# A change to a kernel

A Trainium2 kernel in raw Bass. Each change is traced through the code before it is run; then its result is given, and at the end why.

## The inputs

The reference program's inputs, by name, type and shape:

~~~text
x: float32 [6250, 128]
src: int32 [100000]
dst: int32 [100000]
edge_attr_16: float32 [100000, 16]
edge_type_8: int32 [100000]
edge_weight1: float32 [100000, 1]
L0_gnn_W_l: float32 [128, 128]
L0_gnn_b_l: float32 [128]
L0_gnn_W_r: float32 [128, 128]
L1_gnn_weight: float32 [8, 128, 128]
L1_gnn_bias: float32 [128]
L2_gnn_W: float32 [5, 256, 256]
L2_gnn_w_ih: float32 [768, 256]
L2_gnn_w_hh: float32 [768, 256]
L2_gnn_b_ih: float32 [768]
L2_gnn_b_hh: float32 [768]
L2_gnn_l0_w: float32 [256, 384]
L2_gnn_l0_b: float32 [256]
L2_gnn_l1_w: float32 [128, 256]
L2_gnn_l1_b: float32 [128]
L3_gnn_eW1: float32 [272, 128]
L3_gnn_eb1: float32 [128]
L3_gnn_eW2: float32 [128, 128]
L3_gnn_eb2: float32 [128]
L3_gnn_nW1: float32 [256, 128]
L3_gnn_nb1: float32 [128]
L3_gnn_nW2: float32 [128, 128]
L3_gnn_nb2: float32 [128]
~~~

## The kernel

This version passes the check below. Parts that the changes do not touch are left out, as marked.

~~~python
from contextlib import ExitStack
import concourse.bass as bass
from concourse import mybir
F32 = mybir.dt.float32
I32 = mybir.dt.int32
ALU = mybir.AluOpType
ACT = mybir.ActivationFunctionType
AX = mybir.AxisListType
D = 128
LANES = 125
TILES = 50
NODES = LANES * TILES
PAIRS = TILES // 2
PAIR = 2 * LANES
EDGE_COLS = 800
RELS = 8
ATTR = 16
HALF = 4
RING = 8
G_HALVES = 4
G_RING = G_HALVES * HALF
SLOT = 128
CHUNKS = -(-((LANES * EDGE_COLS + TILES * (SLOT - 1)) // SLOT) // (8 * HALF)) * 8 * HALF
TURNS = CHUNKS // G_RING
DEEP = 8
FETCH = 4
# ... lines 27 to 29 left out
REC2 = 2 + ATTR
STATE = 2 * D
# ... lines 32 to 34 left out
class Steps:
    def __init__(self, eng, sem, start=0):
        self.eng, self.sem, self.done = eng, sem, start
    def __call__(self, ins):
        ins.then_inc(self.sem, 1)
        self.done = self.done + 1
        self.eng.wait_ge(self.sem, self.done)
def semaphores(nc, c):
# ... lines 43 to 46 left out
    def sem(name):
        made.append(nc.alloc_semaphore(name))
        return made[-1]
    c.callback(clear)
    return sem
def tables(nc, c):
    def dram(name, shape, dt=F32):
        return nc.dram_tensor(f"{name}_table", shape, dt, kind="Internal").ap()
# ... lines 55 to 60 stand in the diff
        rel=dram("rel", (NODES * RELS, D)),
        state=dram("state", (NODES, STATE)),
        xcol=dram("xcol", (NODES, D)),
    )
def constants(nc, K):
    with ExitStack() as c:
        sem = semaphores(nc, c)
# ... lines 68 to 72 left out
        def _(pool):
            pool.iota(iota_i[:], pattern=[[1, 128]], base=0, channel_multiplier=0).then_inc(made, 1)
            pool.iota(chunk_i[:], pattern=[[1, TILE_COLS]], base=0, channel_multiplier=TILE_COLS).then_inc(made, 1)
# ... lines 76 to 79 left out
            pool.affine_select(out=K["ident"][:], in_=K["ident"][:], compare_op=ALU.not_equal, fill=1.0,
                               base=0, pattern=[[-1, 128]], channel_multiplier=1).then_inc(made, 1)
            pool.affine_select(out=K["before"][:], in_=K["ones"][:], compare_op=ALU.is_gt, fill=0.0,
                               base=0, pattern=[[1, 128]], channel_multiplier=-1).then_inc(made, 1)
        @block.vector
        def _(dve):
            dve.wait_ge(made, 2)
            dve.tensor_copy(K["iota_row"][:], iota_i[:]).then_inc(cast, 1)
            dve.tensor_copy(K["chunk_no"][:], chunk_i[:]).then_inc(cast, 1)
def sort_edges(nc, K, T, scattered, src, dst, edge_attr, edge_type, edge_weight):
    with ExitStack() as c:
        def sb(name, shape, dt=F32):
# ... lines 92 to 97 stand in the diff
        bucket = sb("bucket", [L, C])
        lane = [sb("dst_lane", [L, C]), sb("src_lane", [L, C])]
# ... lines 100 to 109 stand in the diff
        chunks = sb("chunks", [128, TILES])
        chunks_end = sb("chunks_end", [128, TILES])
        base = sb("base", [L, TILES])
        over = sb("over", [128, TILE_COLS, TILES])
        tile_f = sb("tile_f", [128, TILE_COLS])
        tile_i = [sb("tile1_i", [128, TILE_COLS], I32), sb("tile2_i", [128, TILE_COLS], I32)]
# ... lines 116 to 122 stand in the diff
        step_s = sem("dve_step")
        hist_done, counted = sem("hist_done"), sem("counted")
        tile_done, tile_out = sem("tile_done"), sem("tile_out")
# ... lines 126 to 131 stand in the diff
        def _(sp):
            for t, a in ((key_i[0], dst), (key_i[1], src)):
# ... lines 134 to 140 stand in the diff
            sp.wait_ge(filled, 4)
            slots2 = T["slots2"].rearrange("(p e q) w -> p e (q w)", p=128, e=8)
            for e in range(8):
                sp.dma_start(slots2[:, e, :], fill2[:].rearrange("p q w -> p (q w)")).then_inc(filled_rows, 16)
            for k in range(2):
# ... lines 146 to 152 stand in the diff
            pool.wait_ge(filled, 1)
            pool.memset(K["rec"][:, :, 1:2], -1.0).then_inc(filled, 1)
            pool.memset(fill2[:], 0.0).then_inc(filled, 1)
# ... lines 156 to 203 stand in the diff
                pe.wait_ge(hist_done, k + 1)
                pe.matmul(count_ps[0:L, 0, 0:TILES], K["before"][0:L, 0:L], hist[:], start=True, stop=True)
                pe.matmul(count_ps[:, 1, 0:TILES], K["ones"][0:L, :], hist[:], start=True, stop=True)\
                    .then_inc(counted, 1)
        @block.vector
        def _(dve):
            step = Steps(dve, step_s)
            step(dve.memset(ones_c[:], 1.0))
# ... lines 212 to 218 stand in the diff
                step(dve.tensor_scalar(tmp_i[:], key[k][:], 1.0 / TILES, -0.49, ALU.mult, ALU.add))
                step(dve.tensor_copy(lane[k][:], tmp_i[:]))
                step(dve.scalar_tensor_tensor(bucket[:], lane[k][:], -float(TILES), key[k][:], ALU.mult, ALU.add))
                step(dve.tensor_single_scalar(tmp[:], bucket[:], 0.0, ALU.is_lt))
                step(dve.tensor_tensor(lane[k][:], lane[k][:], tmp[:], ALU.subtract))
                step(dve.scalar_tensor_tensor(bucket[:], tmp[:], float(TILES), bucket[:], ALU.mult, ALU.add))
# ... lines 225 to 227 left out
                at = step.done
                with dve.Fori(0, TILES) as t:
                    step.done = at + t
                    step(dve.tensor_scalar(tmp[:], bucket[:], K["iota_row"][0:L, bass.ds(t, 1)], 0.0,
                                           ALU.is_equal, ALU.add, accum_out=hist[:, bass.ds(t, 1)]))
# ... lines 233 to 239 left out
                step(dve.tensor_tensor(total[:], chunks_end[:], chunks[:], ALU.subtract))
                step(dve.tensor_scalar(total[:], total[:], float(SLOT), -1.0, ALU.mult, ALU.add))
                step(dve.tensor_tensor(base[:], total[0:L, :], count_ps[0:L, 0, 0:TILES], ALU.add))
                step(dve.tensor_tensor(
                    over[:], chunks_end[:, None, :].to_broadcast([128, TILE_COLS, TILES]),
                    K["chunk_no"][:, :, None].to_broadcast([128, TILE_COLS, TILES]), ALU.is_le))
# ... lines 246 to 269 stand in the diff
        block = c.enter_context(nc.Block())
        @block.sync
        def _(sp):
            sp.dma_start(K["rec"][:, 0:CHUNKS, :].rearrange("p q w -> p (q w)"),
                         T["slots1"].rearrange("(p q) w -> p (q w)", p=128)).then_inc(loaded, 16)
# ... lines 275 to 278 left out
class GatherSems:
    def __init__(self, make, row_in, name):
        self.name = name
        def sem(n):
            return make(f"{name}_{n}")
        self.idx_staged = sem("idx_staged")
        self.issued = sem("issued")
# ... lines 286 to 295 left out
def gather_sum(nc, K, S, rnd, table, word, width, by_row=False, weighted=False, count=False):
    NPS = 4
    onehot, rows, idx = K["onehot"], K["rows"], K["idx"]
# ... lines 299 to 301 left out
    with ExitStack() as c:
# ... lines 303 to 316 left out
        def _(pool):
            with pool.Fori(0, TURNS) as i:
                for r in range(G_RING):
                    if r % HALF == 0:
                        pool.wait_ge(S.idx_staged, (rnd * TURNS + i) * G_HALVES + (r // HALF + 1))
                        pool.sem_inc(S.issued, 1)
                    pool.indirect_dma_start(
                        out=rows[:, r, 0:width], out_offset=None, in_=table,
                        in_offset=bass.IndirectOffsetOnAxis(ap=idx[:, r:r + 1], axis=0)).then_inc(S.row_in[r // HALF], 16)
        @block.tensor
        def _(pe):
            pe.sem_inc(S.summed, G_RING)
            with pe.Fori(0, TURNS) as i:
                for r in range(G_RING):
                    if r % HALF == 0:
                        pe.wait_ge(S.onehot, rnd * (TURNS * G_HALVES + 1) + i * G_HALVES + (r // HALF + 1))
                        pe.wait_ge(S.row_in[r // HALF], (rnd * TURNS + i) * (16 * HALF) + 16 * HALF)
# ... lines 334 to 347 left out
        def _(dve):
# ... lines 349 to 352 left out
                        ins = dve.tensor_scalar(onehot[:, h, k, :], K["iota_row"][:, 0:LANES], slot[:, 1:2],
                                                slot[:, 3:4], ALU.is_equal, ALU.mult)
                else:
                    ins = dve.tensor_tensor(onehot[:, h], K["iota_row"][:, None, 0:LANES].to_broadcast([128, HALF, LANES]),
                                            rec[:, bass.ds(chunk, HALF), 1:2].to_broadcast([128, HALF, LANES]),
                                            ALU.is_equal)
# ... lines 359 to 364 left out
            dve.wait_ge(S.zeroed, rnd + (2 if count else 1))
# ... lines 366 to 391 left out
ROWS_A, ROWS_B = 0, TILES * D
# ... lines 393 to 417 left out
    def sb(n, shape, dt=F32):
        return c.enter_context(nc.sbuf_tensor(f"{name}_{n}", shape, dt))
    make = semaphores(nc, c)
    def sem(n):
        return make(f"{name}_{n}")
# ... lines 423 to 425 left out
def layer0_nodes(nc, K, T, x, w_l, b_l, w_r, rel_weight):
    c, sb, sem, bank = phase(nc, "l0")
    with c:
# ... lines 429 to 435 left out
        norm = Norm(sb, sem)
# ... lines 437 to 440 left out
        staged = sem("staged")
# ... lines 442 to 467 left out
        def _(pool):
            def stage(g):
                pool.tensor_copy(xs[:], xrows[:, bass.ds(g * 2, 2), :]).then_inc(staged, 1)
                pool.tensor_copy(aggs[:], agg[:, bass.ds(g * PAIR, PAIR)]).then_inc(staged, 1)
# ... lines 472 to 546 left out
        def _(dve):
# ... lines 548 to 550 left out
            at = step.done
# ... lines 552 to 576 left out
def layer1_nodes(nc, K, T, bias):
    c, sb, sem, bank = phase(nc, "l1")
    with c:
        bias_all = sb("bias_all", [LANES, D])
        y, x2 = sb("y", [LANES, 2, D]), sb("x2", [LANES, 2, D])
        norm = Norm(sb, sem)
# ... lines 583 to 585 left out
        tr_ok, tr_free = sem("tr_ok"), sem("tr_free")
        block = c.enter_context(nc.Block())
        sums = rows_of(K["agg"], ROWS_A)
        rows = rows_of(K["state"], ROWS_B)
# ... lines 590 to 616 left out
        def _(dve):
# ... lines 618 to 620 left out
            with dve.Fori(0, PAIRS) as g:
                step.done = g * (2 + LN_STEPS) + 1
                pair = bass.ds(g * 2, 2)
# ... lines 624 to 630 left out
def first_state(nc, K, T):
    c, sb, sem, bank = phase(nc, "fs")
    with c:
# ... lines 634 to 636 left out
        rows = rows_of(K["state"], ROWS_B)
        @block.sync
        def _(sp):
            state = T["state"].rearrange("(p t) w -> p t w", p=LANES)
# ... lines 641 to 648 left out
        def _(dve):
            dve.memset(zeros[:], 0.0).then_inc(cleared, 1)
            dve.wait_ge(stored, 16 * 7)
            dve.memset(K["state"][:, NODES:2 * NODES], 0.0).then_inc(cleared, 1)
def gated_weights(nc, K, w_ih, w_hh, b_ih, b_hh, l0_w, l1_w):
    c, sb, sem, bank = phase(nc, "gw")
    with c:
# ... lines 656 to 666 left out
        loaded, tr_ok, tr_used = sem("loaded"), sem("tr_ok"), sem("tr_used")
# ... lines 668 to 676 left out
        def _(pe):
            pe.wait_ge(loaded, 16 * 6)
            for n, (src, _) in enumerate(jobs):
                if n >= 2:
                    pe.wait_ge(tr_used, n - 1)
                pe.transpose(tr[n % 2][:, 0:128], src, K["ident"][:]).then_inc(tr_ok, 1)
        @block.scalar
        def _(act):
            for n, (_, dst) in enumerate(jobs):
                act.wait_ge(tr_ok, n + 1)
                act.copy(dst, tr[n % 2][:, 0:128]).then_inc(tr_used, 1)
# ... lines 688 to 693 left out
class WeightSems:
    def __init__(self, make):
        def sem(n):
            return make(f"cw_{n}")
        self.loaded, self.tr_ok, self.wt_ok, self.prod_ok = sem("loaded"), sem("tr_ok"), sem("wt_ok"), sem("prod_ok")
def combined_weight(nc, K, S, rnd, w):
    c, sb, sem, bank = phase(nc, "cw")
    with c:
# ... lines 702 to 712 left out
        def _(pe):
            pe.wait_ge(S.loaded, rnd * 16 + 16)
# ... lines 715 to 718 left out
            last.then_inc(S.tr_ok, 1)
            pe.wait_ge(S.wt_ok, rnd + 1)
# ... lines 721 to 727 left out
        def _(act):
            act.wait_ge(S.tr_ok, rnd + 1)
            act.copy(wt[:].rearrange("p m s -> p (m s)"), tr[:]).then_inc(S.wt_ok, 1)
            act.wait_ge(S.prod_ok, rnd + 1)
# ... lines 732 to 734 left out
        def _(dve):
            dve.wait_ge(S.prod_ok, rnd + 1)
            for s in range(2):
                dve.tensor_copy(K["w_comb"][:, s, N3:GATES], prod[2 * s + 1][:, 0:N3])
class GateSems:
    def __init__(self, make):
        def sem(n):
            return make(f"gru_{n}")
        self.r_ps, self.z_ps, self.n_ps, self.h_ps = sem("r_ps"), sem("z_ps"), sem("n_ps"), sem("h_ps")
# ... lines 744 to 756 stand in the diff
        w_comb, w_hh = K["w_comb"], K["w_hh_t"]
        base = rnd * PAIRS
        credit = rnd * (PAIRS + 1)
        def half(b, s):
            return b[:, s * PAIR:(s + 1) * PAIR]
        @block.tensor
        def _(pe):
            def gates(g, first):
                cols = bass.ds(g * PAIR, PAIR)
# ... lines 766 to 774 left out
                if not first:
                    pe.wait_ge(S.r_ok, base + g)
                product(r_b, 0, True, True).then_inc(S.r_ps, 1)
                if not first:
                    pe.wait_ge(S.t_ok, base + g)
                product(h_b, 2, False, True).then_inc(S.h_ps, 1)
                if not first:
                    pe.wait_ge(S.u_ok, base + g)
                product(n_b, 2, True, False).then_inc(S.n_ps, 1)
                if not first:
                    pe.wait_ge(S.z_ok, base + g)
                product(z_b, 1, True, True).then_inc(S.z_ps, 1)
            def rows(g):
                pe.wait_ge(S.new_ok, base + g + 1)
                pe.wait_ge(S.row_ok, credit + g + 1)
# ... lines 790 to 793 left out
                last.then_inc(S.tr_ok, 1)
            pe.sem_inc(S.tr_ok, 1)
# ... lines 796 to 801 left out
        def _(act):
            def gate(g):
                act.wait_ge(S.r_ps, base + g + 1)
                act.activation(gr[:, 0, :], half(r_b, 0), ACT.Sigmoid, bias=K["b_rz"][:, 0:1])
                act.activation(gr[:, 1, :], half(r_b, 1), ACT.Sigmoid, bias=K["b_rz"][:, 1:2]).then_inc(S.r_ok, 1)
                act.wait_ge(S.z_ps, base + g + 1)
                act.activation(gz[:, 0, :], half(z_b, 0), ACT.Sigmoid, bias=K["b_rz"][:, 2:3])
                act.activation(gz[:, 1, :], half(z_b, 1), ACT.Sigmoid, bias=K["b_rz"][:, 3:4]).then_inc(S.z_ok, 1)
                act.wait_ge(S.u_ok, base + g + 1)
                act.activation(ng[:, 0, :], u[:, 0, :], ACT.Tanh, bias=K["b_n"][:, 0, 0:1])
                act.activation(ng[:, 1, :], u[:, 1, :], ACT.Tanh, bias=K["b_n"][:, 0, 1:2]).then_inc(S.n_ok, 1)
            def rows(g):
                act.wait_ge(S.tr_ok, credit + g + 2)
                act.wait_ge(S.row_free, credit + g + 1)
                act.copy(row[:].rearrange("p j w -> p (j w)"), tr[0:LANES, :]).then_inc(S.row_ok, 1)
            act.sem_inc(S.row_ok, 1)
            gate(0)
            with act.Fori(0, PAIRS - 1) as g:
                act.wait_ge(S.new_ok, base + g + 1)
                gate(g + 1)
                rows(g)
            rows(PAIRS - 1)
        @block.vector
# ... lines 825 to 832 stand in the diff
                    last = dve.scalar_tensor_tensor(u[:, s, :], half(h_b, s), K["b_n"][:, 1, s:s + 1], gr[:, s, :],
                                                    ALU.add, ALU.mult)
                step(last)
                dve.sem_inc(S.t_ok, 1)
                dve.wait_ge(S.n_ps, base + g + 1)
                step(dve.tensor_tensor(u[:], u[:], n_b[:, 0:2 * PAIR].rearrange("p (s n) -> p s n", s=2), ALU.add))
# ... lines 839 to 858 stand in the diff
                sp.wait_ge(S.row_ok, credit + g + 2)
                sp.dma_start(table[:, bass.ds(g * 2, 2), :], row[:]).then_inc(S.stored, 16)
                sp.wait_ge(S.stored, (base + g) * 16 + 16)
                sp.sem_inc(S.row_free, 1)
def layer2_nodes(nc, K, T, l0_b, l1_b, e_w1, e_b1):
    c, sb, sem, bank = phase(nc, "l2")
    with c:
# ... lines 866 to 872 left out
        norm = Norm(sb, sem)
        xt_ps, hid_ps, y_ps, x3t_ps, proj_ps = (bank(n) for n in ("xt_ps", "hid_ps", "y_ps", "x3t_ps", "proj_ps"))
        loaded, staged, step_s = sem("loaded"), sem("staged"), sem("step")
# ... lines 876 to 880 left out
        rows, source_rows = rows_of(K["agg"], ROWS_A), rows_of(K["agg"], ROWS_B)
        state = transposed(K["state"], 2)
        LOADED = 16 * 6
        @block.sync
        def _(sp):
            sp.dma_start(rows, T["x2"].rearrange("(p t) f -> p t f", p=LANES)).then_inc(loaded, 16)
# ... lines 887 to 900 left out
        def _(pool):
            def stage(g):
                pool.tensor_copy(xs[:], rows[:, bass.ds(g * 2, 2), :]).then_inc(staged, 1)
# ... lines 904 to 906 left out
            with pool.Fori(0, PAIRS - 1) as g:
# ... lines 908 to 910 left out
                pool.tensor_copy(rows[:, bass.ds(g * 2, 2), :], x3[:]).then_inc(x3_kept, 1)
            pool.wait_ge(x3_ok, PAIRS)
            pool.tensor_copy(rows[:, TILES - 2:TILES, :], x3[:]).then_inc(x3_kept, 1)
        @block.tensor
        def _(pe):
            def front(g):
                pe.wait_ge(staged, g + 1)
# ... lines 918 to 1006 left out
def edge_mlp(nc, K, T, row_in, e_w1, e_w2, e_b2):
    c, sb, sem, bank = phase(nc, "l3")
    with c:
# ... lines 1010 to 1025 left out
        idx_ok, issued, onehot_ok = sem("idx_ok"), sem("issued"), sem("onehot_ok")
        tr_ps_ok, tr_ok = sem("tr_ps_ok"), sem("tr_ok")
# ... lines 1028 to 1049 left out
        def wait_slots(eng, i, off):
            turn = off // DEEP if i is None else i + off // DEEP
            eng.wait_ge(slots_in[off % DEEP], turn * 16 + 16)
        @block.sync
        def _(sp):
# ... lines 1055 to 1060 left out
            table = T["slots2"].rearrange("(p q) w -> p q w", p=128)
# ... lines 1062 to 1072 left out
        def _(pool):
            with pool.Fori(0, HALVES // FETCH) as i:
                for q in range(FETCH):
                    pool.wait_ge(idx_ok, i * FETCH + (q + 1))
                    pool.sem_inc(issued, 1)
                    for k in range(HALF):
                        r = q * HALF + k
                        pool.indirect_dma_start(
                            out=gathered[:, q, k * D:(k + 1) * D], out_offset=None, in_=T["xcol"],
                            in_offset=bass.IndirectOffsetOnAxis(ap=idx[:, r:r + 1], axis=0)).then_inc(row_in[q], 16)
        @block.tensor
        def _(pe):
            def step(i, off):
                if exists(i, off + 1):
                    q = (off + 1) % DEEP
                    wait_half(pe, onehot_ok, i, off + 1)
                    wait_half(pe, tr_ok, i, off)
                    for k in range(HALF):
                        pe.transpose(onehot_ps[0:LANES, k * SLOT:(k + 1) * SLOT], onehot[:, q, k, :], K["ident"][:])
                    pe.transpose(slots_ps[0:HALF * REC2, 0:SLOT], slots[:, q].rearrange("p k w -> p (k w)"), K["ident"][:])\
                        .then_inc(tr_ps_ok, 1)
                if exists(i, off):
                    tiles = tiles_of(nc, pe, K["tile2"], number(i, off))
                    wait_half(pe, tr_ok, i, off)
                    wait_half(pe, pre1_ok, i, off - 1)
                    pe.matmul(hid_ps[:], slots_t[:, off % 2, :], w_attr[:], start=True, stop=False)
                    for k, tile in enumerate(tiles):
                        last = pe.matmul(hid_ps[:, k * D:(k + 1) * D],
                                         onehot_t[:, off % 2, k * SLOT:(k + 1) * SLOT],
                                         source_rows[:, bass.ds(tile, 1), :].rearrange("p a f -> p (a f)"),
                                         start=False, stop=(k == HALF - 1))
                    last.then_inc(hid_ps_ok, 1)
                if exists(i, off - 1):
                    wait_half(pe, hid_ok, i, off - 1)
                    wait_half(pe, hid_t_ok, i, off - 2)
                    for k in range(HALF):
                        last = pe.transpose(hid_t_ps[:, k * SLOT:(k + 1) * SLOT],
                                            hid[:, (off - 1) % 2, k * D:(k + 1) * D], K["ident"][:])
                    last.then_inc(hid_t_ps_ok, 1)
                if exists(i, off - 2):
                    wait_half(pe, hid_t_ok, i, off - 2)
                    wait_half(pe, pre2_ok, i, off - 3)
                    for k in range(HALF):
                        last = pe.matmul(msg_ps[:, k * D:(k + 1) * D],
                                         hid_t[:, off % 2, k * SLOT:(k + 1) * SLOT], w2[:], start=True, stop=True)
                    last.then_inc(msg_ps_ok, 1)
                if exists(i, off - 3):
                    wait_half(pe, msg_ok, i, off - 3)
                    if i is not None or off - 4 >= 0:
                        pe.wait_ge(added, number(i, off - 3) * HALF)
                    for k in range(HALF):
                        last = pe.matmul(sum_ps[:, k * LANES:(k + 1) * LANES],
                                         msg[:, (off - 3) % 2, k * D:(k + 1) * D], onehot[:, (off - 3) % DEEP, k, :],
                                         start=True, stop=True)
                    last.then_inc(sum_ok, 1)
# ... lines 1128 to 1131 left out
            def step(i, off):
                if exists(i, off + 1):
                    b = (off + 1) % 2
                    wait_half(act, tr_ps_ok, i, off + 1)
                    wait_half(act, hid_ps_ok, i, off - 1)
                    act.copy(onehot_t[:, b, :], onehot_ps[0:LANES, :])
                    act.copy(slots_t[:, b, :], slots_ps[0:HALF * REC2, 0:SLOT]).then_inc(tr_ok, 1)
                if exists(i, off - 1):
                    wait_half(act, hid_t_ps_ok, i, off - 1)
                    wait_half(act, msg_ps_ok, i, off - 3)
                    act.copy(hid_t[:, (off - 1) % 2, :], hid_t_ps[:]).then_inc(hid_t_ok, 1)
                if exists(i, off):
                    wait_half(act, pre1_ok, i, off)
                    wait_half(act, hid_t_ps_ok, i, off - 2)
                    act.activation(hid[:, off % 2, :], pre1[:], ACT.Silu).then_inc(hid_ok, 1)
                if exists(i, off + 3):
                    q = (off + 3) % FETCH
                    wait_slots(act, i, off + 3)
                    wait_half(act, pre1_ok, i, off - 1)
                    act.copy(idx[:, q * HALF:(q + 1) * HALF], slots[:, (off + 3) % DEEP, :, 0]).then_inc(idx_ok, 1)
                if exists(i, off - 2):
                    wait_half(act, pre2_ok, i, off - 2)
                    wait_half(act, sum_ok, i, off - 4)
                    act.activation(msg[:, off % 2, :], pre2[:], ACT.Silu).then_inc(msg_ok, 1)
            run(act, step)
        @block.vector
        def _(dve):
            def step(i, off):
                tiles = tiles_of(nc, dve, K["tile2"], number(i, off - 3)) if exists(i, off - 3) else []
                if exists(i, off + 2):
                    q = (off + 2) % DEEP
                    wait_slots(dve, i, off + 2)
                    wait_half(dve, sum_ok, i, off + 2 - DEEP)
                    dve.tensor_tensor(onehot[:, q], K["iota_row"][:, None, 0:LANES].to_broadcast([128, HALF, LANES]),
                                      slots[:, q, :, 1:2].to_broadcast([128, HALF, LANES]), ALU.is_equal)\
                        .then_inc(onehot_ok, 1)
                if exists(i, off):
                    wait_half(dve, hid_ps_ok, i, off)
                    turn = off // FETCH if i is None else i * (DEEP // FETCH) + off // FETCH
                    dve.wait_ge(row_in[off % FETCH], turn * (16 * HALF) + 16 * HALF)
                    wait_half(dve, hid_ok, i, off - 1)
                    dve.tensor_tensor(pre1[:], hid_ps[:], gathered[:, off % FETCH, :], ALU.add).then_inc(pre1_ok, 1)
                if exists(i, off - 2):
                    wait_half(dve, msg_ps_ok, i, off - 2)
                    wait_half(dve, msg_ok, i, off - 3)
                    dve.tensor_tensor(pre2[:].rearrange("p (k f) -> p k f", k=HALF),
                                      msg_ps[:].rearrange("p (k f) -> p k f", k=HALF),
                                      b2[:, None, :].to_broadcast([128, HALF, D]), ALU.add).then_inc(pre2_ok, 1)
                if exists(i, off - 3):
                    wait_half(dve, sum_ok, i, off - 3)
                    for k, tile in enumerate(tiles):
                        if i is not None or (off - 3) * HALF + k > 0:
                            dve.wait_ge(added, number(i, off - 3) * HALF + k)
                        a = sums[:, bass.ds(tile * LANES, LANES)]
                        dve.tensor_tensor(a, a, sum_ps[:, k * LANES:(k + 1) * LANES], ALU.add).then_inc(added, 1)
# ... lines 1187 to 1191 left out
def layer3_nodes(nc, K, T, n_w1, n_b1, n_w2, n_b2, out):
    c, sb, sem, bank = phase(nc, "l4")
    with c:
# ... lines 1195 to 1202 left out
        PARTS = 5
        xt_ps, hid_ps, y_ps = bank("xt_ps"), bank("hid_ps"), bank("y_ps")
        loaded, staged, step_s = sem("loaded"), sem("staged"), sem("step")
        xt_ps_ok, xt_ok, hid_ps_ok, hid_ok, y_ps_ok, y_used = (
            sem("xt_ps_ok"), sem("xt_ok"), sem("hid_ps_ok"), sem("hid_ok"), sem("y_ps_ok"), sem("y_used"))
        var_ok, std_ok, part_ok, stored, passed = (sem("var_ok"), sem("std_ok"), sem("part_ok"), sem("stored"),
                                                   sem("passed"))
        block = c.enter_context(nc.Block())
        rows = rows_of(K["agg"], ROWS_A)
        sums = K["state"]
        @block.sync
        def _(sp):
# ... lines 1215 to 1219 left out
            for q in range(PARTS):
                t = slice(q * TILES // PARTS, (q + 1) * TILES // PARTS)
                sp.wait_ge(part_ok, q + 1)
                sp.dma_start(out.rearrange("(p t) f -> p t f", p=LANES)[:, t, :], rows[:, t, :]).then_inc(stored, 16)
            sp.wait_ge(stored, 16 * PARTS)
        @block.gpsimd
        def _(pool):
            pool.sem_inc(y_kept, 1)
            pool.tensor_copy(xs[:], rows[:, 0:2, :]).then_inc(staged, 1)
            with pool.Fori(0, PAIRS - 1) as g:
                pool.wait_ge(hid_ps_ok, g + 1)
                pool.tensor_copy(xs[:], rows[:, bass.ds(g * 2 + 2, 2), :]).then_inc(staged, 1)
                pool.wait_ge(y_ok, g + 1)
                pool.tensor_copy(rows[:, bass.ds(g * 2, 2), :], y[:]).then_inc(y_kept, 1)
            pool.wait_ge(y_ok, PAIRS)
            pool.tensor_copy(rows[:, TILES - 2:TILES, :], y[:]).then_inc(y_kept, 1)
        @block.tensor
        def _(pe):
            def front(g):
                pe.wait_ge(staged, g + 1)
# ... lines 1240 to 1261 left out
        def _(act):
            act.wait_ge(loaded, 80)
            act.sem_inc(hid_ok, 1)
            with act.Fori(0, PAIRS) as g:
                act.wait_ge(xt_ps_ok, g + 1)
                act.copy(xt[:], xt_ps[:, 0:PAIR]).then_inc(xt_ok, 1)
                act.wait_ge(hid_ps_ok, g + 1)
                act.wait_ge(y_ps_ok, g + 1)
                act.activation(hid[:], hid_ps[:, 0:PAIR], ACT.Silu, bias=b1[:]).then_inc(hid_ok, 1)
# ... lines 1271 to 1273 left out
        def _(dve):
# ... lines 1275 to 1277 left out
            with dve.Fori(0, PAIRS) as g:
# ... lines 1279 to 1289 left out
                dve.sem_inc(passed, 1)
# ... lines 1291 to 1294 left out
            dve.wait_ge(var_kept, PAIRS)
            dve.wait_ge(y_kept, PAIRS + 1)
# ... lines 1297 to 1305 left out
def gnn(nc, x, src, dst, edge_attr_16, edge_type_8, edge_weight1, L0_gnn_W_l, L0_gnn_b_l, L0_gnn_W_r,
# ... lines 1307 to 1309 left out
    with ExitStack() as c:
        K = {}
        def buffers(*specs):
            for name, shape, *dt in specs:
                K[name] = c.enter_context(nc.sbuf_tensor(name, shape, *(dt or [F32])))
        T = tables(nc, c)
        buffers(("ident", [128, 128]), ("iota_row", [128, 128]), ("ones", [128, 128]), ("before", [128, 128]),
                ("chunk_no", [128, TILE_COLS]), ("eps", [128, 1]), ("rec", [128, PAD_CHUNKS, REC1]),
                ("tile1", [1, CHUNKS], I32), ("tile2", [1, CHUNKS], I32))
# ... lines 1319 to 1325 stand in the diff
            def scoped(*specs):
                for name, shape, *dt in specs:
                    K[name] = g.enter_context(nc.sbuf_tensor(name, shape, *(dt or [F32])))
            scoped(("onehot", [128, G_HALVES, HALF, LANES]), ("rows", [128, G_RING, STATE]),
                   ("idx", [128, G_RING], I32))
            with ExitStack() as q:
                K["cnt"] = q.enter_context(nc.sbuf_tensor("cnt", [LANES, TILES], F32))
                gather_sum(nc, K, GatherSems(semaphores(nc, q), sems("g0_row_in", G_HALVES), "g0"), 0, x, 0, D, count=True)
                layer0_nodes(nc, K, T, x, L0_gnn_W_l, L0_gnn_b_l, L0_gnn_W_r, L1_gnn_weight)
            with ExitStack() as q:
                gather_sum(nc, K, GatherSems(semaphores(nc, q), sems("g1_row_in", G_HALVES), "g1"), 0, T["rel"], 2, D, by_row=True, weighted=True)
                layer1_nodes(nc, K, T, L1_gnn_bias)
                first_state(nc, K, T)
            scoped(("w_ih_t", [128, 2, GATES]), ("w_hh_t", [128, 2, GATES]), ("w_comb", [128, 2, GATES]),
# ... lines 1340 to 1350 stand in the diff
_INS = ["x", "src", "dst", "edge_attr_16", "edge_type_8", "edge_weight1", "L0_gnn_W_l", "L0_gnn_b_l", "L0_gnn_W_r",
        "L1_gnn_weight", "L1_gnn_bias", "L2_gnn_W", "L2_gnn_w_ih", "L2_gnn_w_hh", "L2_gnn_b_ih", "L2_gnn_b_hh",
        "L2_gnn_l0_w", "L2_gnn_l0_b", "L2_gnn_l1_w", "L2_gnn_l1_b", "L3_gnn_eW1", "L3_gnn_eb1", "L3_gnn_eW2",
        "L3_gnn_eb2", "L3_gnn_nW1", "L3_gnn_nb1", "L3_gnn_nW2", "L3_gnn_nb2"]
_OUTS = [((NODES, D), "float32")]
# ... lines 1356 to 1366 left out
    for i, (shape, dtype) in enumerate(_OUTS):
# ... lines 1368 to 1373 left out
~~~

## The check

Each version is built for the chip and then run in the instruction-level simulator with its race detector on. The run must end, and the outputs must be finite and agree with the reference within bounds. A version can fail by a data race, a semaphore race, a deadlock, NaN or inf, wrong values, a read of memory that it has not written, or a refusal by the build. The simulator fills memory that was never written with NaN and refuses most reads of bytes that still belong to an earlier tile.

## Change 1, to the kernel above

~~~diff
--- before.py
+++ after.py
@@ -55,6 +55,8 @@
     return dict(
         slots1=dram("slots1", (SLOT * CHUNKS, REC1)),
         slots2=dram("slots2", (SLOT * CHUNKS, REC2)),
+        edges2=dram("edges2", (LANES * EDGE_COLS, REC2)),
+        rows2=dram("rows2", (LANES * EDGE_COLS,), I32),
         tile_of_chunk1=dram("tile_of_chunk1", (SLOT * TILE_COLS,), I32),
         tile_of_chunk2=dram("tile_of_chunk2", (SLOT * TILE_COLS,), I32),
         x2=dram("x2", (NODES, D)),
@@ -92,6 +94,7 @@
             return c.enter_context(nc.sbuf_tensor(name, shape, dt))
         sem = semaphores(nc, c)
         L, C = LANES, EDGE_COLS
+        PARTS = 4
         key_i = [sb("dst_i", [L, C], I32), sb("src_i", [L, C], I32)]
         type_i = sb("type_i", [L, C], I32)
         key = [sb("dst_f", [L, C]), sb("src_f", [L, C])]
@@ -100,10 +103,13 @@
         row = [sb("dst_row", [L, C]), sb("src_row", [L, C])]
         tmp = sb("tmp", [L, C])
         tmp_i = sb("tmp_i", [L, C], I32)
+        rank, slot_i = sb("rank", [L, C]), sb("slot_i", [L, C], I32)
         ones_c = sb("ones_c", [L, C])
         norm = sb("norm", [L, C])
         rel_row = sb("rel_row", [L, C])
-        attr = sb("attr", [L, C * ATTR])
+        rec2 = sb("rec2", [L, C, REC2])
+        attr = sb("attr", [L, C // PARTS, ATTR])
+        rows2_i = sb("rows2_i", [L, C], I32)
         hist = sb("hist", [L, TILES])
         total = sb("total", [128, TILES])
         total_i = sb("total_i", [128, TILES], I32)
@@ -116,7 +122,6 @@
         fill2 = sb("fill2", [128, CHUNKS // 8, REC2])
         row_stage = sb("row_stage", [L, RING], I32)
         rec1_stage = sb("rec1_stage", [L, RING, REC1])
-        rec2_stage = sb("rec2_stage", [L, RING, REC2])
         count_ps = c.enter_context(nc.psum_tensor("count_ps", [128, 2, 256], F32))
         keys_in, rest_in = sem("keys_in"), sem("rest_in")
         filled, filled_rows = sem("filled"), sem("filled_rows")
@@ -126,6 +131,7 @@
         rows_done = sem("rows_done")
         staged, stage_step = sem("staged"), sem("stage_step")
         issued, passed = sem("issued"), sem("passed")
+        attr_in, attr_used, rec2_ok, rec2_out = sem("attr_in"), sem("attr_used"), sem("rec2_ok"), sem("rec2_out")
         block = c.enter_context(nc.Block())
         SC_TURNS = EDGE_COLS // RING
         @block.sync
@@ -134,7 +140,11 @@
                 sp.dma_start(t[:], a.rearrange("(p c) -> p c", p=L)).then_inc(keys_in, 16)
             sp.dma_start(type_i[:], edge_type.rearrange("(p c) -> p c", p=L)).then_inc(rest_in, 16)
             sp.dma_start(norm[:], edge_weight.rearrange("(p c) o -> p (c o)", p=L)).then_inc(rest_in, 16)
-            sp.dma_start(attr[:], edge_attr.rearrange("(p c) k -> p (c k)", p=L)).then_inc(rest_in, 16)
+            for q in range(PARTS):
+                if q > 0:
+                    sp.wait_ge(attr_used, q)
+                sp.dma_start(attr[:], edge_attr.rearrange("(p c) k -> p c k", p=L)
+                             [:, q * C // PARTS:(q + 1) * C // PARTS, :]).then_inc(attr_in, 16)
             sp.wait_ge(filled, 2)
             sp.dma_start(T["slots1"].rearrange("(p q) w -> p (q w)", p=128),
                          K["rec"][:, 0:CHUNKS, :].rearrange("p q w -> p (q w)")).then_inc(filled_rows, 16)
@@ -146,7 +156,11 @@
                 sp.wait_ge(tile_done, k + 1)
                 sp.dma_start(T[f"tile_of_chunk{k + 1}"].rearrange("(p j) -> p j", p=128), tile_i[k][:])\
                     .then_inc(tile_out, 16)
+            sp.wait_ge(rec2_ok, PARTS + 3)
+            sp.dma_start(T["edges2"].rearrange("(p c) w -> p c w", p=L), rec2[:]).then_inc(rec2_out, 16)
+            sp.dma_start(T["rows2"].rearrange("(p c) -> p c", p=L), rows2_i[:]).then_inc(rec2_out, 16)
             sp.wait_ge(tile_out, 32)
+            sp.wait_ge(rec2_out, 32)
         @block.gpsimd
         def _(pool):
             pool.memset(K["rec"][:], 0.0).then_inc(filled, 1)
@@ -156,48 +170,41 @@
             pool.wait_ge(filled, 3)
             pool.memset(fill2[:, :, 1:2], -1.0).then_inc(filled, 1)
             pool.wait_ge(filled_rows, 16 * 9)
-            for k, (table, stage) in enumerate(((T["slots1"], rec1_stage), (T["slots2"], rec2_stage))):
-                with pool.Fori(0, SC_TURNS) as i:
-                    for r in range(RING):
-                        if r % HALF == 0:
-                            pool.wait_ge(staged, i * 2 + (k * SC_TURNS * 2 + r // HALF + 1))
-                            pool.sem_inc(issued, 1)
-                        pool.indirect_dma_start(
-                            out=table, out_offset=bass.IndirectOffsetOnAxis(ap=row_stage[:, r:r + 1], axis=0),
-                            in_=stage[:, r, :], in_offset=None).then_inc(scattered[k][r], 16)
-            for k in range(2):
+            with pool.Fori(0, SC_TURNS) as i:
                 for r in range(RING):
-                    pool.wait_ge(scattered[k][r], 16 * SC_TURNS)
+                    if r % HALF == 0:
+                        pool.wait_ge(staged, i * 2 + (r // HALF + 1))
+                        pool.sem_inc(issued, 1)
+                    pool.indirect_dma_start(
+                        out=T["slots1"], out_offset=bass.IndirectOffsetOnAxis(ap=row_stage[:, r:r + 1], axis=0),
+                        in_=rec1_stage[:, r, :], in_offset=None).then_inc(scattered[r // HALF], 16)
+            for h in range(2):
+                pool.wait_ge(scattered[h], 16 * HALF * SC_TURNS)
         @block.scalar
         def _(act):
-            def stage(k, i, h, first):
+            def stage(i, h, first):
                 s = slice(h * HALF, h * HALF + HALF)
                 cols = bass.ds(i * RING + h * HALF, HALF)
-                if first and k == 1:
-                    for r in range(h * HALF, h * HALF + HALF):
-                        act.wait_ge(scattered[0][r], 16 * SC_TURNS)
                 if not first:
-                    for r in range(h * HALF, h * HALF + HALF):
-                        act.wait_ge(scattered[k][r], i * 16)
-                act.copy(row_stage[:, s], row[k][:, cols]).then_inc(stage_step, 1)
-                if k == 0:
-                    for w, t in enumerate((key[1], lane[0], rel_row)):
-                        act.copy(rec1_stage[:, s, w], t[:, cols]).then_inc(stage_step, 1)
-                    act.copy(rec1_stage[:, s, 3], norm[:, cols]).then_inc(staged, 1)
-                else:
-                    for w, t in enumerate((key[0], lane[1])):
-                        act.copy(rec2_stage[:, s, w], t[:, cols]).then_inc(stage_step, 1)
-                    act.copy(rec2_stage[:, s, 2:REC2],
-                             attr[:, bass.ds((i * RING + h * HALF) * ATTR, HALF * ATTR)]
-                             .rearrange("p (c k) -> p c k", k=ATTR)).then_inc(staged, 1)
-            act.wait_ge(rest_in, 48)
-            for k in range(2):
-                act.wait_ge(rows_done, k + 1)
-                for h in range(2):
-                    stage(k, 0, h, True)
-                with act.Fori(1, SC_TURNS) as i:
+                    act.wait_ge(scattered[h], i * (16 * HALF))
+                act.copy(row_stage[:, s], row[0][:, cols]).then_inc(stage_step, 1)
+                for w, t in enumerate((key[1], lane[0], rel_row)):
+                    act.copy(rec1_stage[:, s, w], t[:, cols]).then_inc(stage_step, 1)
+                act.copy(rec1_stage[:, s, 3], norm[:, cols]).then_inc(staged, 1)
+            for q in range(PARTS):
+                act.wait_ge(attr_in, 16 * (q + 1))
+                act.copy(rec2[:, q * C // PARTS:(q + 1) * C // PARTS, 2:REC2], attr[:]).then_inc(attr_used, 1)
+            act.sem_inc(rec2_ok, PARTS)
+            act.wait_ge(rest_in, 32)
+            act.wait_ge(rows_done, 1)
+            for h in range(2):
+                stage(0, h, True)
+            for q in range(PARTS):
+                act.wait_ge(rows_done, q + 1)
+                act.sem_inc(passed, 1)
+                with act.Fori(max(1, q * SC_TURNS // PARTS), (q + 1) * SC_TURNS // PARTS) as i:
                     for h in range(2):
-                        stage(k, i, h, False)
+                        stage(i, h, False)
         @block.tensor
         def _(pe):
             for k in range(2):
@@ -212,7 +219,7 @@
             dve.wait_ge(keys_in, 32)
             step(dve.tensor_copy(key[0][:], key_i[0][:]))
             step(dve.tensor_copy(key[1][:], key_i[1][:]))
-            dve.wait_ge(rest_in, 48)
+            dve.wait_ge(rest_in, 32)
             step(dve.tensor_copy(tmp[:], type_i[:]))
             step(dve.scalar_tensor_tensor(rel_row[:], key[1][:], float(RELS), tmp[:], ALU.mult, ALU.add))
             for k in range(2):
@@ -246,24 +253,31 @@
                 step(dve.tensor_reduce(tile_f[:], over[:], AX.X, ALU.add))
                 step(dve.tensor_single_scalar(tile_i[k][:], tile_f[:], float(TILES - 1), ALU.min))
                 dve.sem_inc(tile_done, 1)
-                at = step.done
-                with dve.Fori(0, TILES) as t:
-                    step.done = at + t * 3
-                    step(dve.tensor_scalar(tmp[:], bucket[:], K["iota_row"][0:L, bass.ds(t, 1)], None, ALU.is_equal))
-                    step(dve.tensor_tensor_scan(norm_free(key_i[0]), ones_c[:], tmp[:],
-                                                base[:, bass.ds(t, 1)], ALU.mult, ALU.add))
-                    dve.sem_inc(passed, 1)
-                    step(dve.copy_predicated(row[k][:], tmp[:].bitcast(I32), norm_free(key_i[0])))
-                step.done = at + TILES * 3
-                step(dve.tensor_copy(tmp_i[:], row[k][:]))
-                step(dve.tensor_scalar(key_i[0][:], tmp_i[:], 7, None, ALU.arith_shift_right))
-                step(dve.tensor_scalar(tmp_i[:], tmp_i[:], SLOT - 1, None, ALU.bitwise_and))
-                step(dve.tensor_copy(bucket[:], key_i[0][:]))
-                step(dve.tensor_copy(tmp[:], tmp_i[:]))
-                step(dve.scalar_tensor_tensor(row[k][:], tmp[:], float(CHUNKS), bucket[:], ALU.mult, ALU.add))
-                dve.sem_inc(rows_done, 1)
-def norm_free(t):
-    return t[:].bitcast(F32)
+                parts = PARTS if k == 0 else 1
+                for q in range(parts):
+                    cols = slice(q * C // parts, (q + 1) * C // parts)
+                    at = step.done
+                    with dve.Fori(0, TILES) as t:
+                        step.done = at + t * 4
+                        step(dve.tensor_scalar(tmp[:, cols], bucket[:, cols], K["iota_row"][0:L, bass.ds(t, 1)],
+                                               None, ALU.is_equal))
+                        step(dve.tensor_tensor_scan(rank[:, cols], ones_c[:, cols], tmp[:, cols],
+                                                    base[:, bass.ds(t, 1)], ALU.mult, ALU.add))
+                        dve.sem_inc(passed, 1)
+                        step(dve.copy_predicated(row[k][:, cols], tmp[:, cols].bitcast(I32), rank[:, cols]))
+                        step(dve.tensor_copy(base[:, bass.ds(t, 1)], rank[:, cols.stop - 1:cols.stop]))
+                    step.done = at + TILES * 4
+                    step(dve.tensor_copy(tmp_i[:, cols], row[k][:, cols]))
+                    step(dve.tensor_scalar(slot_i[:, cols], tmp_i[:, cols], 7, None, ALU.arith_shift_right))
+                    step(dve.tensor_scalar(tmp_i[:, cols], tmp_i[:, cols], SLOT - 1, None, ALU.bitwise_and))
+                    step(dve.tensor_copy(rank[:, cols], slot_i[:, cols]))
+                    step(dve.tensor_copy(tmp[:, cols], tmp_i[:, cols]))
+                    step(dve.scalar_tensor_tensor(row[k][:, cols], tmp[:, cols], float(CHUNKS), rank[:, cols],
+                                                  ALU.mult, ALU.add))
+                    dve.sem_inc(rows_done, 1)
+            dve.tensor_copy(rec2[:, :, 0], key[0][:]).then_inc(rec2_ok, 1)
+            dve.tensor_copy(rec2[:, :, 1], lane[1][:]).then_inc(rec2_ok, 1)
+            dve.tensor_copy(rows2_i[:], row[1][:]).then_inc(rec2_ok, 1)
 def load_slots(nc, K, T):
     with ExitStack() as c:
         loaded = semaphores(nc, c)("slots_loaded")
@@ -744,13 +758,21 @@
         self.r_ok, self.z_ok = sem("r_ok"), sem("z_ok")
         self.t_ok, self.u_ok, self.n_ok = sem("t_ok"), sem("u_ok"), sem("n_ok")
         self.step, self.new_ok = sem("step"), sem("new_ok")
-        self.kept, self.tr_ok, self.row_ok = sem("kept"), sem("tr_ok"), sem("row_ok")
+        self.tr_ok, self.row_ok = sem("tr_ok"), sem("row_ok")
         self.row_free, self.stored = sem("row_free"), sem("stored")
-def gated_update(nc, K, T, S, rnd):
+        self.edges_in, self.staged, self.issued = sem("edges_in"), sem("staged"), sem("issued")
+def gated_update(nc, K, T, S, scattered, rnd, rounds):
+    cols = EDGE_COLS // rounds
+    turns = cols // RING
+    assert cols * rounds == EDGE_COLS and turns * RING == cols
     c, sb, sem, bank = phase(nc, "gru")
     with c:
         gr, gz, u, ng, dd, new = (sb(n, [128, 2, PAIR]) for n in ("gr", "gz", "u", "ng", "dd", "new"))
         row = sb("row", [LANES, 2, STATE])
+        targets = sb("targets", [LANES, cols], I32)
+        target_stage, edge_stage = sb("target_stage", [LANES, RING], I32), sb("edge_stage", [LANES, RING, REC2])
+        edges = K["rows"][0:LANES].rearrange("p r w -> p (r w)")[:, 0:cols * REC2]\
+            .rearrange("p (c w) -> p c w", w=REC2)
         r_b, z_b, n_b, h_b, tr = (bank(n) for n in ("r", "z", "n", "h", "tr"))
         block = c.enter_context(nc.Block())
         state, agg = transposed(K["state"], 2), transposed(K["agg"], 2)
@@ -825,8 +847,8 @@
         def _(dve):
             step = Steps(dve, S.step)
             with dve.Fori(0, PAIRS) as g:
-                step.done = (base + g) * 5
-                cols = bass.ds(g * PAIR, PAIR)
+                step.done = (base + g) * 6
+                pair = bass.ds(g * PAIR, PAIR)
                 dve.wait_ge(S.r_ok, base + g + 1)
                 dve.wait_ge(S.h_ps, base + g + 1)
                 for s in range(2):
@@ -839,20 +861,43 @@
                 dve.sem_inc(S.u_ok, 1)
                 dve.wait_ge(S.n_ok, base + g + 1)
                 dve.wait_ge(S.z_ok, base + g + 1)
-                step(dve.tensor_tensor(dd[:], state[:, :, cols], ng[:], ALU.subtract))
+                step(dve.tensor_tensor(dd[:], state[:, :, pair], ng[:], ALU.subtract))
                 step(dve.tensor_tensor(dd[:], dd[:], gz[:], ALU.mult))
-                dve.wait_ge(S.kept, credit + g + 1)
                 dve.wait_ge(S.tr_ok, credit + g + 1)
                 step(dve.tensor_tensor(new[:], dd[:], ng[:], ALU.add))
                 dve.sem_inc(S.new_ok, 1)
+                step(dve.tensor_copy(state[:, :, pair], new[:]))
         @block.gpsimd
         def _(pool):
-            pool.sem_inc(S.kept, 1)
-            with pool.Fori(0, PAIRS) as g:
-                pool.wait_ge(S.new_ok, base + g + 1)
-                pool.tensor_copy(state[:, :, bass.ds(g * PAIR, PAIR)], new[:]).then_inc(S.kept, 1)
+            def turn(i, first):
+                for h in range(2):
+                    stage = slice(h * HALF, h * HALF + HALF)
+                    at = bass.ds(i * RING + h * HALF, HALF)
+                    if not first:
+                        pool.wait_ge(scattered[h], (rnd * turns + i) * (16 * HALF))
+                    pool.tensor_copy(target_stage[:, stage], targets[:, at]).then_inc(S.staged, 1)
+                    pool.tensor_copy(edge_stage[:, stage, :], edges[:, at, :]).then_inc(S.staged, 1)
+                    pool.wait_ge(S.staged, (rnd * turns + i) * 4 + (2 * h + 2))
+                    pool.sem_inc(S.issued, 1)
+                    for r in range(h * HALF, h * HALF + HALF):
+                        pool.indirect_dma_start(
+                            out=T["slots2"],
+                            out_offset=bass.IndirectOffsetOnAxis(ap=target_stage[:, r:r + 1], axis=0),
+                            in_=edge_stage[:, r, :], in_offset=None).then_inc(scattered[h], 16)
+            pool.wait_ge(S.edges_in, rnd * 32 + 32)
+            pool.sem_inc(S.issued, 1)
+            turn(0, True)
+            with pool.Fori(1, turns) as i:
+                turn(i, False)
+            for h in range(2):
+                pool.wait_ge(scattered[h], (rnd + 1) * (turns * 16 * HALF))
+            pool.sem_inc(S.issued, 1)
         @block.sync
         def _(sp):
+            part = bass.ds(rnd * cols, cols)
+            sp.dma_start(targets[:], T["rows2"].rearrange("(p c) -> p c", p=LANES)[:, part]).then_inc(S.edges_in, 16)
+            sp.dma_start(edges, T["edges2"].rearrange("(p c) w -> p c w", p=LANES)[:, part, :])\
+                .then_inc(S.edges_in, 16)
             table = T["state"].rearrange("(p t) w -> p t w", p=LANES)
             sp.sem_inc(S.row_free, 1)
             with sp.Fori(0, PAIRS) as g:
@@ -1319,7 +1364,7 @@
         constants(nc, K)
         def sems(name, n):
             return [c.enter_context(nc.semaphore(f"{name}{r}")) for r in range(n)]
-        sort_edges(nc, K, T, [sems("scattered1_", RING), sems("scattered2_", RING)], src, dst, edge_attr_16, edge_type_8, edge_weight1)
+        sort_edges(nc, K, T, sems("scattered1_", 2), src, dst, edge_attr_16, edge_type_8, edge_weight1)
         load_slots(nc, K, T)
         buffers(("agg", [128, 2 * TILES * D]), ("state", [128, 2 * TILES * D]))
         with ExitStack() as g:
@@ -1340,11 +1385,13 @@
                    ("l0_t", [128, 3, 256]), ("l1_t", [128, 2, D]), ("b_rz", [128, 4]), ("b_n", [128, 2, 2]))
             gated_weights(nc, K, L2_gnn_w_ih, L2_gnn_w_hh, L2_gnn_b_ih, L2_gnn_b_hh, L2_gnn_l0_w, L2_gnn_l1_w)
             with ExitStack() as q:
+                rounds = L2_gnn_W.shape[0]
+                scattered = sems("scattered2_", 2)
                 gather_s, weight_s, gate_s = GatherSems(semaphores(nc, q), sems("g2_row_in", G_HALVES), "g2"), WeightSems(semaphores(nc, q)), GateSems(semaphores(nc, q))
-                with nc.Fori(0, L2_gnn_W.shape[0]) as rnd:
+                with nc.Fori(0, rounds) as rnd:
                     combined_weight(nc, K, weight_s, rnd, L2_gnn_W)
                     gather_sum(nc, K, gather_s, rnd, T["state"], 0, STATE)
-                    gated_update(nc, K, T, gate_s, rnd)
+                    gated_update(nc, K, T, gate_s, scattered, rnd, rounds)
             layer2_nodes(nc, K, T, L2_gnn_l0_b, L2_gnn_l1_b, L3_gnn_eW1, L3_gnn_eb1)
         edge_mlp(nc, K, T, sems("edge_row_in", FETCH), L3_gnn_eW1, L3_gnn_eW2, L3_gnn_eb2)
         layer3_nodes(nc, K, T, L3_gnn_nW1, L3_gnn_nb1, L3_gnn_nW2, L3_gnn_nb2, out)
~~~

### Trace

1. The diff in order.
 - tables: adds DRAM `edges2` (100000 × 18) and `rows2` (100000 int32).
 - sort_edges buffers: `PARTS = 4`; adds `rank`, `slot_i`, `rec2` [125, 800, 18], `rows2_i`; `attr` shrinks to [125, 200, 16]; `rec2_stage` goes. New semaphores `attr_in`, `attr_used`, `rec2_ok`, `rec2_out`.
 - sync: four attr loads through one buffer; stores of `rec2` and `rows2_i`.
 - Pool: scatters only `slots1`, on two `scattered` semaphores.
 - scalar: fills `rec2` from `attr`, then stages `rec1` by parts.
 - vector: ranks by parts with a carry in `base`, then fills `rec2` columns 0 and 1, and `rows2_i`.
 - gated_update: `kept` goes; DVE writes `state`; Pool scatters a slice of `edges2` into `slots2` each round, staged in `K["rows"]`.
 - gnn: passes `scattered` and `rounds`.

2. Does SBUF still hold sort_edges? The [125, 800] tiles number 15 before and 18 now: 57600 bytes. `rec2` is 800·18·4 = 57600 and `attr` 12800. Together these make 128000. `fill2` is 104·18·4 = 7488, and `tile1` plus `tile2` 6656; `rec` and the rest are some 20 KiB at plausible widths. That is roughly 160 KB against about 208 KiB, so the sum is not near the limit.

3. Does the rank carry work? `CHUNKS` is 832. For k=0, q=0 the columns are 0–199, q=1 200–399, q=3 600–799. Within tile t the scan begins at `base[:, t]` and adds the mask, so its last element is base plus this part's count. `tensor_copy(base[...], rank[:, cols.stop - 1:cols.stop])` leaves that for the next part. There are four `step` calls per trip and `step.done = at + t * 4`, then `at + TILES * 4`; the counts agree. k=1 has one part and `base` is recomputed for it. `rank` replaces the borrowed `key_i[0]`, and the scan writes it before `copy_predicated` reads it. No stale value enters.

4. Does the scalar engine read `row[0]` too early? Turns 0–24 need columns 0–199 and follow `rows_done` ≥ 1; turns 25–49 need 200–399 and follow ≥ 2; the last, 75–99, follow ≥ 4. DVE then works only on later columns, and for k=1 on `row[1]` and `lane[1]`. The columns do not meet.

5. Does reuse of the staging ring hold? At trip i the scalar engine waits `scattered[h]` ≥ 64·i: four DMAs of 16 for each earlier turn, and no DMA of turn i in that half is issued before. So the total can only come from complete DMAs: 64 at i=1, 3200 at i=50, 6336 at i=99. Pool waits `staged` ≥ 2i+h+1, one increment per half. Both pairings balance.

6. Does the attr buffer survive its reload? The sync engine waits `attr_used` ≥ 1, 2, 3 before parts 1, 2, 3; each comes from `act.copy(...).then_inc(attr_used, 1)`, which fires on completion. The scalar engine waits `attr_in` 16, 32, 48, 64, and only one load is in flight at a time. Reloads are ordered. The fourth copy raises `attr_used` to 4, and no printed line waits for 4.

7. Who orders the store of `rec2` after its writers? The DMA follows `sp.wait_ge(rec2_ok, PARTS + 3)`, that is 7. DVE's three copies carry `then_inc(rec2_ok, 1)`, so those three count completions. The other 4 come at once from `act.sem_inc(rec2_ok, PARTS)`, a separate instruction right after the loop of copies. Is that increment a completion signal for the copies? The Trainium skill's PSUM page says that the sequencer executes semaphore operations itself and waits only for earlier instructions to be dispatched, not to complete, so such an increment can fire with engine work in flight. Between the fourth copy, which writes `rec2[:, 600:800, 2:18]`, and the `sem_inc` stands no wait: the preceding `act.wait_ge(attr_in, 64)` concerns the load.

8. Can another path close step 7? Copies 1 to 3 are covered by sync's own waits on `attr_used`. For the fourth, sync's other waits are `filled`, `tile_done` and `rec2_ok`. The printed DVE lines wait on its own step semaphore, `keys_in` and `rest_in`, none raised by the scalar engine; PE's counting follows DVE. Later scalar copies raise `stage_step` and `staged`, which reach Pool, and sync does not wait on Pool after that. So the DMA `T["edges2"] <- rec2` is unordered with the fourth copy's write. In time the DVE work makes the copy finish long before, yet no semaphore states it. Elsewhere the visible code puts a `step` wait ahead of such increments, as in `step(last)` then `dve.sem_inc(S.t_ok, 1)`; here that wait is missing.

9. Do the remaining `rec2` writers clash? DVE writes columns 0 and 1, the scalar engine 2 to 17: disjoint bytes. `key[0]`, `lane[1]` and `row[1]` were written under `step`. `rec2_out` 32 is both stores in full, so block end is covered for DRAM.

10. gated_update, state: the DVE adds a sixth step and uses `(base + g) * 6`. `new` is rewritten only after `tr_ok` and after the state copy's own step wait, which replaces `kept`. PE's reads of pair g precede: DVE has waited on `h_ps`, and on `r_ok` and `z_ok`, which follow the r and z products. PE's next pair has other columns. Removing `kept` costs nothing.

11. gated_update, scatter: `edges` lies in `K["rows"]`, 4096 words per partition. Five rounds would give cols 160 and 2880 words, four rounds 3600. `edges_in` 32·rnd+32 is two full loads. `staged` takes four per turn, and the waits are 4·turn+2 and +4. At the end both `scattered` counts reach (rnd+1)·turns·64 before the block ends, so the next gather overwrites `rows` safely, granted that blocks end in a barrier. `slots2` was filled before, under `filled_rows` 144.

12. Weighing: the counts, the carry and the later scatter hold. The one access without an order is the store of `rec2` against the scalar engine's last attr copy, and it does not depend on timing luck for a detector that follows semaphores. The remaining doubt is whether the simulator treats `sem_inc` as ordered after the engine's earlier copy. The forecast is a data race in sort_edges.

Verdict before the run: it fails with a data race (chance of passing: 32 in 100).

### Result

The version failed with a data race.

~~~text
RaceCondition: Single-core race (core 0)
READ(rec2) without proper synchronization with prior op WRITE(rec2) which is Activation instruction #4, but this READ is only synchronized with Activation instructions through #3. The current op is SDMA packets on HWDGE queue of SP (qSPDynamicHW) engines 0,1,2,3,4 (#19 on engine 0).
Prior Instruction I-188 : ACT TensorCopy wait:S[attr_in]>=64 out=[dt.float32@rec2_set+10802:[[14400, 125], [18, 200], [1, 16]]] in=[dt.float32@attr_set:[[3200, 125], [1, 3200]]]  update:S[attr_used]++1
Current Instruction I-123 :  SP DMACopy wait:S[rec2_ok]>=7 out=[dt.float32@edges2_table_set:[[14400, 125], [1, 14400]]] in=[dt.float32@rec2_set:[[14400, 125], [1, 14400]]] queue=qSPDynamicHW mode=Copy oob_is_err=True cce_op=AluOpType.bypass single_packet=False ant_dge_precooked=True  update:S[rec2_out]+=16
~~~

## Trying a fix

Steps 7 and 8 found it: I-188 is the fourth `attr` copy, Activation #4, while SP's `attr_used` waits cover only #3. I-123's `rec2_ok` 7 includes four from the unwaited `sem_inc`. The scalar engine must wait for `attr_used` 4 first.

~~~diff
--- before.py
+++ after.py
@@ -195,4 +195,5 @@
                 act.wait_ge(attr_in, 16 * (q + 1))
                 act.copy(rec2[:, q * C // PARTS:(q + 1) * C // PARTS, 2:REC2], attr[:]).then_inc(attr_used, 1)
+            act.wait_ge(attr_used, PARTS)
             act.sem_inc(rec2_ok, PARTS)
             act.wait_ge(rest_in, 32)
~~~

Four completed copies raise `attr_used` to exactly 4, so the wait ends, and `rec2_ok` 7 then covers both engines' writes to `rec2`. SP's three lower waits and all totals stay as they were, with no new space. The main risk is a second fault that this race hid, most likely in the scatter inside `gated_update` or its left-out neighbours. A pass is more likely than not. Chance of passing: 77 in 100.

The patched version passed the check.

The run confirms that the added wait closes the reported race and that no second fault shows in the simulator; the patched version was not run on a chip. The patch cures the fault. The scalar engine now waits for its last attr copy before it goes on to stage `rec1`. A wait for `attr_used` at `PARTS` on the sync engine, before the store, would be another place.

## Why change 1 failed

The deciding rule is in the Trainium skill's PSUM page: a semaphore operation runs on the sequencer once earlier instructions are dispatched, not complete, while an increment attached to the engine instruction fires on its completion.

Before the change the attr data went through `rec2_stage`. The copy that filled its attr words carried `then_inc(staged, 1)` itself, and Pool waited for `staged` before it issued the scatter.

On a chip nothing enforces the order either. Yet the 7 also needs three DVE copies that come after all the ranking loops, so the attr copy has very likely landed long before. Harm is unlikely but not excluded (not run).

The trace in hindsight. The forecast was right. Steps 7 and 8 decided it, and both hold, but for a detail of step 8 on which nothing turns: only `staged` reaches Pool, and no printed line waits for `stage_step`. The sums recount: 18 tiles of [125, 800], 57600 bytes for `rec2`, 832 chunks, 3200 and 6336 for `scattered`, 144 for `filled_rows`. The result settles the closing doubt of step 12: the checker does not treat `sem_inc` as ordered after the engine's earlier copy. Step 11 rested on a barrier at block end, and the space total in step 2 on plausible widths for unseen tiles. That the patched version passes with those parts unchanged is consistent with them.

To carry over. When a change signals finished engine work with a separate `sem_inc` on the same engine, check that a wait that covers that work's completion, or an explicit drain, stands before the `sem_inc`, or such a wait on the other engine before the access that needs the work, and check the last trip of a loop apart, since reload waits may cover all trips but the last.
